# A change to a kernel

A Trainium2 kernel in raw Bass. Each change is traced through the code before it is run; then its result is given, and at the end why.

## The inputs

From the reference program:

~~~python
kernel_name = 'mk_adj_preln_d4_adj_r2_6fa247'
~~~

The reference program's inputs, by name, type and shape:

~~~text
x: float32 [128, 64, 256]
adj: bool [128, 64, 64]
L0_gnn_Wq: float32 [256, 256]
L0_gnn_bq: float32 [256]
L0_gnn_Wk: float32 [256, 256]
L0_gnn_bk: float32 [256]
L0_gnn_Wv: float32 [256, 256]
L0_gnn_bv: float32 [256]
L0_gnn_Wo: float32 [256, 256]
L0_gnn_bo: float32 [256]
L1_gnn_Wq: float32 [256, 256]
L1_gnn_Wk: float32 [256, 256]
L1_gnn_Wv: float32 [256, 256]
L1_gnn_Wo: float32 [256, 256]
L1_gnn_bo: float32 [256]
L2_gnn_W: float32 [4, 256, 256]
L2_gnn_bW: float32 [4, 256]
L2_gnn_attn: float32 [4, 256, 256]
L2_gnn_A_w: float32 [256, 1024]
L2_gnn_fc_w: float32 [256, 256]
L2_gnn_g1_w: float32 [256, 256]
L2_gnn_g2_w: float32 [256, 256]
L2_gnn_gbias: float32 [256]
L3_gnn_Wq: float32 [256, 256]
L3_gnn_Wk: float32 [256, 256]
L3_gnn_Wv: float32 [256, 256]
L3_gnn_Wo: float32 [256, 256]
L3_gnn_bo: float32 [256]
~~~

## The kernel

This version passes the check below. Parts that the changes do not touch are left out, as marked.

~~~python
from contextlib import ExitStack
import concourse.bass as bass
import numpy as np
from concourse import mybir
F32 = mybir.dt.float32
F32R = mybir.dt.float32r
BF16 = mybir.dt.bfloat16
U8 = mybir.dt.uint8
ALU = mybir.AluOpType
ACT = mybir.ActivationFunctionType
AX_X = mybir.AxisListType.X
P = 128
SQ = 64
D = 256
DC = D // P
NB = 4
TOK = NB * SQ
TT = TOK // P
H2 = 4
L2 = 3
LO = 32
RH = LO + H2
SLOTS = 2
EPS = 1e-5
MASKED = -1e30
ATT = [dict(layer=0, heads=8, mats=0, bias=1), dict(layer=1, heads=4, mats=4, bias=2),
       dict(layer=3, heads=4, mats=8, bias=3)]
HEADS_AT = [((0, 4), (1, 5), (3, 2), (6, 7)), ((0, 1), (3, 2)), ((0, 1), (3, 2))]
# ... lines 29 to 31 left out
SPLITS = [(M_W, R_WT, 4), (0, 0, 4), (4, 4, 4), (8, 8, 4), (M_A, R_AW, 4), (M_FG, R_FCT, 1), (M_G2, R_G2T, 1)]
# ... lines 33 to 60 left out
H_BANKS, O_BANKS, Y_BANKS = (0, 3), (2, 0), (2, 3)
E_BANKS, HEAD_BANKS, G_BANKS, HAT_BANKS = (2, 3, 0, 1), (3, 1), (0, 1), (3, 2)
ORDER = {
# ... lines 64 to 73 left out
    "dve": (48, (
# ... lines 75 to 77 left out
        0, 3, 1, 0, 1, 1, 0, 0, 2, 2)),
    "pool": (46, (
        0, 0, 0, 0, 1, 0, 1, 0, 0, 0, 0, 0, 0, 0, 1, 0, 0, 0, 0, 2, 0, 0, 3, 0, 0, 0, 1, 4, 0, 0, 0, 0, 3,
        1, 0, 0, 0, 0, 9, 0, 0, 0, 0, 0, 0, 4, 1, 0, 2, 0, 7, 2, 0, 4, 0, 2, 0, 0, 0, 0, 0, 7, 3, 0, 0, 2,
# ... lines 82 to 84 left out
class Counts:
    def __init__(self, i, keep=lambda x: x):
        self.once = keep(i + 1)
        self.before = None if isinstance(i, int) and i == 0 else keep(i * 16)
        self.two = [keep(i * 2 + (n + 1)) for n in range(2)]
        self.four = [keep(i * 4 + (n + 1)) for n in range(4)]
        self.six = [keep(i * 6 + (n + 1)) for n in range(6)]
        self.eight = [keep(i * 8 + (n + 1)) for n in range(8)]
        self.att = [keep(i * 3 + (n + 1)) for n in range(3)]
        self.dma = keep(i * 16 + 16)
        self.dma2 = keep(i * 32 + 32)
def build(nc, x_in, adjq_in, adjt_in, mats_in, cols_in, rows_in, cst_in, out):
    GROUPS = x_in.shape[0] // TOK
    ITERS = GROUPS // SLOTS
# ... lines 99 to 103 left out
    with ctx:
        def sb(name, shape, dt, scope=ctx):
            return scope.enter_context(nc.sbuf_tensor(name, shape, dt))
        def sem(name):
            return ctx.enter_context(nc.semaphore(name))
        WHI = sb("w_hi", [P, MATS, DC, D], F32R)
        WLO = sb("w_lo", [P, MATS, DC, D], F32R)
        ROWS = sb("bias_rows", [P, H2 * D], F32R)
        SELR = sb("sel_rows", [P, 4, P], F32R)
        CF = sb("consts", [P, P + SQ + 1 + H2], F32)
        STATIC = sb("static_masks", [P, 3, SQ], BF16)
        COLS = sb("bias_cols", [P, 12], F32)
        CVEC = sb("c_vec", [P, DC, H2], F32)
        UVEC = sb("u_vec", [P, 2, DC, RH], F32R)
        S0 = sb("s0", [RH, 1], F32)
        IDENT = CF[:, 0:P]
        EYE = CF[:, P:P + SQ]
        HALF = CF[:, P + SQ:P + SQ + 1]
        HEADS = CF[:, P + SQ + 1:P + SQ + 1 + H2]
        X, XN, HT, MASKA, MASKO, ADJ8, ADJT8, SMALL = ([] for _ in range(8))
# ... lines 124 to 132 left out
        STATS = [m[:, 0:12].rearrange("p (t c) -> p t c", t=TT) for m in SMALL]
        MV = [m[:, 12:16].rearrange("p (t c) -> p t c", t=TT) for m in SMALL]
        VE = [m[:, 16:18] for m in SMALL]
        RSTD = [m[:, 18:20] for m in SMALL]
        ROWMAX = [m[:, 20:36] for m in SMALL]
        ROWSUM = [m[:, 36:52] for m in SMALL]
        RECIP = [m[:, 52:68] for m in SMALL]
        scope = ExitStack()
        RAWM = sb("raw_mats", [P, RAW, DC, D], F32, scope)
        T1 = RAWM[:, R_WT:R_WT + H2, :, :]
        RAWR = sb("raw_rows", [P, H2 * D], F32, scope)
        RAWRH = HT[0][:, :, :, :].rearrange("p j c k -> p (j c k)")
        RAWC = sb("raw_consts", [P, CST], F32, scope)
        A1 = sb("attn_b", [P, DC, H2], F32, scope)
        S0M = sb("s0_matrix", [RH, H2], F32, scope)
        BPAD = sb("b_padded", [P, DC, RH], F32, scope)
        UPAD = sb("u_padded", [P, DC, RH], F32, scope)
# ... lines 150 to 164 left out
        WIDE, AT, F, RS, CT = ([] for _ in range(5))
# ... lines 166 to 172 left out
        PS = ctx.enter_context(nc.psum_tensor("ps", [P, 8, 512], F32))
        def bank(s, n):
            return PS[:, 4 * s + n, :]
        def o_view(s, c):
            return PS[:, 4 * s + O_BANKS[c]:4 * s + O_BANKS[c] + 2, 0:P].rearrange("p e (t q) -> p t e q", q=SQ)
        def e_view(s, part, oc, h):
            return WIDE[s][:, part, oc, :].rearrange("p (b h q) -> p b h q", h=H2, q=SQ)[:, :, h, :]
        def e_bank(s, b, oc):
            return bank(s, b)[:, oc * TOK:oc * TOK + TOK].rearrange("p (b q) -> p b q", q=SQ)
        def tanh_buf(s, t):
            return XN[s][:, :] if t == 0 else F[s][:, 0:512]
        ONCE = (["r_ps", "r_hi", "r_lo", "r4_ready", "hh_ready", "hl_ready",
                 "ha_sb", "x_ha", "hat_ps", "hat_hi", "hat_lo", "res2"])
        TWICE = ["diff", "gated", "s2_ps", "tanh", "at_f", "at_hi", "at_lo", "rs_ps", "rs_hi", "rs_lo", "g_ps", "gate_t", "masks"]
        FOUR = ["e_ps", "e_hi", "e_lo", "ah_ps", "ah_hi", "ah_lo", "hp_ps", "ct_hi", "ct_lo", "ha_mm"]
        NORM = ["bn", "var", "ve", "rstd", "xn_ready", "hT_ps", "hT_hi", "hT_lo"]
        ATTS = ["q_ps", "k_ps", "v_ps", "q_sb", "k_sb", "v_sb", "s_ps", "masked", "rowmax", "exp", "recip", "probs",
                 "pt_ps", "pt_sb", "o_ps", "oT_hi", "oT_lo", "y_ps", "res"]
        S = [{n: sem(f"{n}_{s}") for n in ONCE + TWICE + FOUR + NORM + ATTS + ["x_in", "adj_in", "adjT_in", "stored"]}
# ... lines 192 to 197 left out
        NORM_OF = (0, 1, 3, 2)
        def norm_count(a, v):
            return v.four[NORM_OF[a]]
        def units(a):
            first, blocks = ((0, 2), (4, 1), (6, 1))[a]
            return [(first + 2 * j + cj, 2 * j + cj, j, cj) for j in range(blocks) for cj in range(2)]
        def turned(a):
            us = units(a)
            return [us[0:2], us[2:4]] if len(us) == 4 else [us[0:1], us[1:2]]
        def norm_halves(a, v):
            return v.eight[2 * NORM_OF[a]:2 * NORM_OF[a] + 2]
        def att_steps(a):
            us = units(a)
            softmax = []
            for i in range(len(us) + 1):
                softmax += [("mask", a, u) for u in us[i:i + 1]] + [("max", a, u) for u in us[max(i - 1, 0):i]]
            return ([("bn", a, 0), ("bn", a, 1), ("stats", a, 0), ("norm", a, 0)] + [("masks", a, 0)] * (a == 0)
                    + [("turn", a, 0), ("turn", a, 1), ("q", a, 0), ("k", a, 0), ("v", a, 0)]
                    + [("scores", a, 0)] + softmax + [("soft", a, u) for u in us]
                    + [("pt", a, 0), ("pt", a, 1), ("heads", a, 0), ("pv", a, 0), ("pv", a, 1),
                       ("out", a, 0), ("out", a, 1)])
        L2_STEPS = ([("bn", L2, 0), ("bn", L2, 1), ("stats", L2, 0), ("norm", L2, 0), ("turn", L2, 0), ("turn", L2, 1),
                     ("r", L2, 0)] + [("e", L2, h) for h in range(H2)]
                    + [("h", L2, 0), ("s2", L2, 0), ("s2", L2, 1), ("a", L2, 0), ("a", L2, 1), ("ah", L2, 0), ("ah", L2, 1),
                       ("hp", L2, 0), ("hp", L2, 1), ("ha", L2, 0), ("hp", L2, 2), ("ha", L2, 1), ("hp", L2, 3),
                       ("hf", L2, 0), ("ha", L2, 2), ("ha", L2, 3), ("hf", L2, 1), ("hat", L2, 0), ("hat", L2, 1),
                       ("g", L2, 0), ("g", L2, 1), ("sum", L2, 0)])
        STEPS = att_steps(0) + att_steps(1) + L2_STEPS + att_steps(2)
        def passes(eng, step, order, unrolled=False):
            n = len(STEPS)
            lag, merge = order
            assert len(merge) == n and sum(merge) == n
            def turn(first, now, before):
                done = 0
                for k in range(n):
                    step(0, STEPS[k], now)
                    for done in range(done + 1, done + merge[k] + 1):
                        if done > lag:
                            step(1, STEPS[done - lag - 1], now)
                        elif not first:
                            step(1, STEPS[n - lag + done - 1], before)
# ... lines 239 to 244 left out
                    turn(False, Counts(i + 1, eng.snap), Counts(i, eng.snap))
            last = Counts(ITERS - 1)
            for k in range(n - lag, n):
                step(1, STEPS[k], last)
        def alone(eng):
            eng.sem_inc(setup["waited"], 1)
        @block.sync
        def _(sp):
            sp.dma_start(RAWC[:, :], cst_in).then_inc(cst_ready, 16)
            sp.dma_start(COLS[:, :], cols_in).then_inc(cst_ready, 16)
            sp.dma_start(RAWR[0:SQ, :], rows_in).then_inc(cst_ready, 16)
            for n in (4, 3, 5, 0, 1, 2, 6, 7):
                sp.dma_start(RAWM[:, 4 * n:4 * n + 4, :, :],
                             mats_in[4 * n:4 * n + 4, :, :].rearrange("m (c p) o -> p m c o", p=P)
                             ).then_inc(raw_sems[max(n - 2, 0)], 16)
            sp.wait_ge(setup["zeroed"], 1)
            def load_x(s, g):
                sp.dma_start(X[s][:, :].rearrange("p (t d) -> p t d", t=TT), x_v[:, g, :, :]).then_inc(S[s]["x_in"], 16)
            def load_adj(s, g):
                for half in range(2):
                    sp.dma_start(ADJ8[s][SQ * half:SQ * half + SQ, :], adjq_v[:, g, :]).then_inc(S[s]["adj_in"], 16)
            def load_adjT(s, g):
                for e in range(2):
                    sp.dma_start(ADJT8[s][SQ * e:SQ * e + SQ, :, e, :], adjt_v[e, :, g, :, :]
                                 ).then_inc(S[s]["adjT_in"], 16)
            for s in range(SLOTS):
                load_x(s, s)
                load_adj(s, s)
                load_adjT(s, s)
            def turn(s, g, gnext, now):
                if gnext is not None:
                    sp.wait_ge(S[s]["masks"], now.two[0])
                    alone(sp)
                    sp.wait_ge(S[s]["at_f"], now.two[1])
                    alone(sp)
                    load_adj(s, gnext)
                    load_adjT(s, gnext)
                sp.wait_ge(S[s]["res"], now.six[5])
                if gnext is not None:
                    alone(sp)
                    load_x(s, gnext)
                sp.dma_start(out_v[:, g, :, :], XN[s][:, :].rearrange("p (t d) -> p t d", t=TT)
                             ).then_inc(S[s]["stored"], 16)
            if ITERS > 1:
                with sp.Fori(0, ITERS - 1) as i:
                    now = Counts(i, sp.snap)
                    for s in range(SLOTS):
                        turn(s, sp.snap(i * SLOTS + s), sp.snap(i * SLOTS + SLOTS + s), now)
            for s in range(SLOTS):
                turn(s, GROUPS - SLOTS + s, None, Counts(ITERS - 1))
                sp.wait_ge(S[s]["stored"], 16 * ITERS)
        @block.gpsimd
        def _(pool):
            nc.gpsimd.memset(RAWR[SQ:P, :], 0.0).then_inc(setup["padded"], 1)
            pool.wait_ge(setup["padded"], 1)
            nc.gpsimd.memset(UPAD[:, :, :], 0.0)
            nc.gpsimd.memset(BPAD[:, :, :], 0.0)
            for s in range(SLOTS):
                last = nc.gpsimd.memset(ADJT8[s][:, :, :, :], 0.0)
            last.then_inc(setup["zeroed"], 1)
            def step(s, what, v):
                k, a, i = what
                sm = S[s]
                if k == "stats":
                    n = norm_count(a, v)
                    pool.wait_ge(sm["ve"], n)
                    nc.gpsimd.tensor_tensor(RSTD[s], VE[s], HALF.broadcast_to([P, TT]), ALU.pow
                                            ).then_inc(sm["rstd"], 1)
                elif k == "r":
                    pool.wait_ge(sm["r_lo"], v.once)
                    nc.gpsimd.tensor_tensor(
                        R4[s][:, :].rearrange("p (b h q) -> p b h q", h=H2, q=SQ),
                        RS[s][:, 0:TOK].bitcast(F32).rearrange("p (b q) -> p b q", q=SQ).unsqueeze(2).broadcast_to([P, NB, H2, SQ]),
                        HEADS.unsqueeze(1).unsqueeze(3).broadcast_to([P, NB, H2, SQ]), ALU.mult
                        ).then_inc(sm["r4_ready"], 1)
                elif k == "hat" and i == 0:
                    pool.wait_ge(sm["ha_sb"], v.once)
                    nc.gpsimd.tensor_tensor(X[s][:, :], X[s][:, :], F[s][:, 0:512], ALU.add).then_inc(sm["x_ha"], 1)
            pool.wait_ge(setup["consts"], 1)
            pool.wait_ge(setup["vec_ps"], 2)
            for s in range(SLOTS):
                last = nc.gpsimd.memset(RS[s][:, 0:TOK].bitcast(F32), 0.0)
            last.then_inc(setup["terms_zero"], 1)
            passes(pool, step, ORDER["pool"])
        @block.tensor
        def _(pe):
            def mm(o, lhsT, rhs, start, stop):
                return nc.tensor.matmul(o, lhsT, rhs, start=start, stop=stop, skip_group_check=True)
            def split3(o, terms, start=True, stop=True):
                n = 3 * len(terms)
                i = 0
                for lh, ll, rh, rl in terms:
                    for a, b in ((lh, rh), (lh, rl), (ll, rh)):
                        last = mm(o, a, b, start and i == 0, stop and i == n - 1)
                        i += 1
                return last
            bcol = COLS[:, 4:12].rearrange("p (h c) -> p h c", h=H2)
            pe.wait_ge(setup["consts"], 1)
            pe.wait_ge(raw_sems[1], 16)
            pe.wait_ge(raw_sems[3], 16)
            for h in range(H2):
                for oc in range(DC):
                    for c in range(DC):
                        last = mm(PS[:, h, oc * D:oc * D + D], RAWM[:, R_ATT + h, c, oc * P:oc * P + P],
                                  RAWM[:, R_WNAT + h, c, :], c == 0, c == DC - 1)
                last.then_inc(setup["t1_ps"], 1)
            for h in range(H2):
                for oc in range(DC):
                    for c in range(DC):
                        last = mm(PS[:, 4, oc * H2 + h:oc * H2 + h + 1], RAWM[:, R_ATT + h, c, oc * P:oc * P + P],
                                  bcol[:, h, c:c + 1], c == 0, c == DC - 1)
            last.then_inc(setup["vec_ps"], 1)
            for h in range(H2):
                pe.wait_ge(setup["t1_sb"], h + 1)
                for ic in range(DC):
                    for c in range(DC):
                        last = mm(PS[:, h, ic * D:ic * D + D], RAWM[:, R_WNAT + h, c, ic * P:ic * P + P],
                                  T1[:, h, c, :], c == 0, c == DC - 1)
                last.then_inc(setup["g_ps"], 1)
            pe.wait_ge(raw_sems[5], 16)
            for ic in range(DC):
                for c in range(DC):
                    last = mm(PS[:, 5, ic * D:ic * D + D], RAWM[:, R_FCNAT, c, ic * P:ic * P + P],
                              RAWM[:, R_G1T, c, :], c == 0, c == DC - 1)
            last.then_inc(setup["g_ps"], 1)
            pe.wait_ge(setup["vec_sb"], 1)
            for h in range(H2):
                for ic in range(DC):
                    for c in range(DC):
                        at = ic * H2 + h
                        mm(PS[:, 6, at:at + 1], T1[:, h, c, ic * P:ic * P + P], bcol[:, h, c:c + 1],
                           c == 0, c == DC - 1)
                        mm(PS[:, 7, at:at + 1], RAWM[:, R_WNAT + h, c, ic * P:ic * P + P], A1[:, c, h:h + 1],
                           c == 0, c == DC - 1)
            for c in range(DC):
                last = mm(PS[0:RH, 4, 0:H2], BPAD[:, c, :], A1[:, c, :], c == 0, c == DC - 1)
            last.then_inc(setup["vec_ps"], 1)
            pe.wait_ge(setup["consts"], 2)
            pe.wait_ge(setup["zeroed"], 1)
            pe.wait_ge(setup["w_lo"], len(SPLITS))
            pe.wait_ge(setup["g_lo"], H2 + 1)
            pe.wait_ge(setup["vec_sb"], 3)
            pe.wait_ge(setup["rows"], 4)
            def transposed_h(s, a, c, v):
                for t in range(TT):
                    if c == 0:
                        pe.wait_ge(S[s]["xn_ready"], norm_halves(a, v)[t])
                    last = nc.tensor.transpose(bank(s, H_BANKS[c])[:, t * P:t * P + P],
                                               XN[s][:, t * D + c * P:t * D + c * P + P], IDENT)
                last.then_inc(S[s]["hT_ps"], 1)
            def features_out(s, o, m, oc, halves=None):
                for c in range(DC):
                    if halves:
                        pe.wait_ge(S[s]["hT_hi"], halves[c])
                    mm(o, WHI[:, m, c, oc * P:oc * P + P], HT[s][:, 0, c, :], c == 0, False)
                    mm(o, WLO[:, m, c, oc * P:oc * P + P], HT[s][:, 0, c, :], False, False)
                for c in range(DC):
                    if halves:
                        pe.wait_ge(S[s]["hT_lo"], halves[c])
                    last = mm(o, WHI[:, m, c, oc * P:oc * P + P], HT[s][:, 1, c, :], False, c == DC - 1)
                return last
            def tokens_out(o, actT, t, m, bias=None, start=True, ready=(), halves=()):
                at = slice(t * P, t * P + P)
                for c in range(DC):
                    if ready and t == 0:
                        pe.wait_ge(ready[0], halves[c])
                    mm(o, actT(0, c)[:, at], WHI[:, m, c, :], start and c == 0, False)
                    mm(o, actT(0, c)[:, at], WLO[:, m, c, :], False, False)
                for c in range(DC):
                    if ready and t == 0:
                        pe.wait_ge(ready[1], halves[c])
                    last = mm(o, actT(1, c)[:, at], WHI[:, m, c, :], False, bias is None and c == DC - 1)
                if bias is not None:
                    last = mm(o, SELR[:, 1, :], ROWS[:, bias * D:bias * D + D], False, True)
                return last
            def att(s, k, a, i, v):
# ... lines 421 to 425 left out
                elif k in ("q", "k"):
                    b = 1 if k == "q" else 2
                    for oc in range(DC):
                        last = features_out(s, bank(s, b)[:, oc * TOK:oc * TOK + TOK], L["mats"] + b - 1, oc,
                                            norm_halves(a, v) if k == "q" and oc == 0 else None)
                    last.then_inc(sm[k + "_ps"], 1)
                elif k == "v":
                    for t in range(TT):
                        last = tokens_out(bank(s, 3)[:, t * D:t * D + D], lambda j, c: HT[s][:, j, c, :], t,
                                          L["mats"] + 2, 0 if a == 0 else None)
                    last.then_inc(sm["v_ps"], 1)
                elif k == "scores":
# ... lines 438 to 479 left out
            def l2(s, k, i, v):
                sm, n = S[s], v.once
                wide = lambda j, c: WIDE[s][:, j, c, :]
                ct = lambda h: (CT[s][:, 0, :], CT[s][:, 1, :]) if h % 2 == 0 else (AT[s][:, 0, 0, :], AT[s][:, 1, 0, :])
                if k == "turn":
                    transposed_h(s, L2, i, v)
# ... lines 486 to 494 left out
                    last.then_inc(sm["r_ps"], 1)
                elif k == "e":
                    if i == H2 - 1:
                        pe.wait_ge(sm["r_lo"], n)
                    for oc in range(DC):
                        last = features_out(s, bank(s, E_BANKS[i])[:, oc * TOK:oc * TOK + TOK], M_G + i, oc)
                    last.then_inc(sm["e_ps"], 1)
                elif k == "s2":
                    o = bank(s, 2 + i)
                    keys = lambda j, c: HT[s][:, j, c, i * P:i * P + P]
                    cols = slice(i * 512, i * 512 + 512)
                    if i == 0:
                        pe.wait_ge(sm["e_lo"], v.eight[1])
                        pe.wait_ge(sm["e_hi"], v.four[3])
                    for c in range(DC):
                        mm(o, keys(0, c), wide(0, c)[:, cols], c == 0, False)
                        mm(o, keys(1, c), wide(0, c)[:, cols], False, False)
                    for c in range(DC):
                        if i == 0:
                            pe.wait_ge(sm["e_lo"], v.eight[6 + c])
                        mm(o, keys(0, c), wide(1, c)[:, cols], False, False)
                    if i == 0:
                        pe.wait_ge(sm["r4_ready"], n)
                    mm(o, SELR[:, 3, :], R4[s][:, i * 512:i * 512 + 512], False, True
                       ).then_inc(sm["s2_ps"], 1)
                elif k == "a":
                    for j, part in enumerate(("at_hi", "at_lo")):
                        pe.wait_ge(sm[part], v.two[i])
                        last = mm(bank(s, i), SELR[:, 0, :], AT[s][:, j, i, :], j == 0, j == 1)
                    last.then_inc(sm["rs_ps"], 1)
                elif k == "ah":
                    for c in range(DC):
                        if i:
                            pe.wait_ge(sm["rs_lo"], v.two[c])
                        at = i * D + c * P
                        split3(bank(s, 2 * (1 - i) + c), [(CT[s][:, 0, at:at + P], CT[s][:, 1, at:at + P],
                                                           AT[s][:, 0, i, :], AT[s][:, 1, i, :])]
                               ).then_inc(sm["ah_ps"], 1)
                elif k == "hp":
                    part = lambda x: x.rearrange("p (b h q) -> p b h q", h=H2, q=SQ)[:, :, i, :]
                    if i == 0:
                        pe.wait_ge(sm["ah_lo"], v.four[1])
                    for oc in range(DC):
                        o = bank(s, HEAD_BANKS[i % 2])[:, oc * TOK:oc * TOK + TOK]
                        for c in range(DC):
                            if i == 0 and oc == 0:
                                pe.wait_ge(sm["ah_hi"], v.four[2 + c])
                            mm(o, WHI[:, M_W + i, c, oc * P:oc * P + P], part(wide(0, c)), c == 0, False)
                            mm(o, WLO[:, M_W + i, c, oc * P:oc * P + P], part(wide(0, c)), False, False)
                        mm(o, ROWS[:, i * D + oc * P:i * D + oc * P + P], part(RS[s][:, :]), False, False)
                        for c in range(DC):
                            if i == 0 and oc == 0:
                                pe.wait_ge(sm["ah_lo"], v.four[2 + c])
                            last = mm(o, WHI[:, M_W + i, c, oc * P:oc * P + P], part(wide(1, c)), False, c == DC - 1)
                    last.then_inc(sm["hp_ps"], 1)
                elif k == "ha":
                    hi, lo = ct(i)
                    tiles = [(t, c, c * TOK + t * P) for t in range(TT) for c in range(DC)]
                    pe.wait_ge(sm["ct_hi"], v.four[i])
                    for t, c, at in tiles:
                        mm(bank(s, 2)[:, t * D:t * D + D], hi[:, at:at + P], WHI[:, M_A + i, c, :],
                           i == 0 and t == 0 and c == 0, False)
                        mm(bank(s, 2)[:, t * D:t * D + D], hi[:, at:at + P], WLO[:, M_A + i, c, :], False, False)
                    pe.wait_ge(sm["ct_lo"], v.four[i])
                    for t, c, at in tiles:
                        last = mm(bank(s, 2)[:, t * D:t * D + D], lo[:, at:at + P], WHI[:, M_A + i, c, :],
                                  False, i == H2 - 1 and t == TT - 1 and c == DC - 1)
                    last.then_inc(sm["ha_mm"], 1)
                elif k == "hf":
                    o = bank(s, G_BANKS[i])
                    split3(o, [(HT[s][:, 0, c, i * P:i * P + P], HT[s][:, 1, c, i * P:i * P + P],
                                WHI[:, M_FG:M_FG + 2, c, :], WLO[:, M_FG:M_FG + 2, c, :]) for c in range(DC)],
                           stop=False)
                    mm(o[:, D:2 * D], SELR[:, 2, :], ROWS[:, 0:D], False, False)
                elif k == "hat":
                    if i == 0:
                        pe.wait_ge(sm["ha_sb"], n)
                    for t in range(TT):
                        last = nc.tensor.transpose(bank(s, HAT_BANKS[i])[:, t * P:t * P + P],
                                                   F[s][:, t * D + i * P:t * D + i * P + P], IDENT)
                    last.then_inc(sm["hat_ps"], 1)
                elif k == "g":
                    tokens_out(bank(s, G_BANKS[i])[:, D:2 * D], lambda j, c: CT[s][:, j, c * TOK:c * TOK + TOK], i,
                               M_G2, start=False, ready=(sm["hat_hi"], sm["hat_lo"]), halves=v.two).then_inc(sm["g_ps"], 1)
            def step(s, what, v):
                k, a, i = what
                if a == L2:
                    l2(s, k, i, v)
                else:
                    att(s, k, a, i, v)
            passes(pe, step, ORDER["pe"], unrolled=True)
        @block.scalar
        def _(act):
            fn = nc.scalar.activation
            act.wait_ge(cst_ready, 48)
            fn(CF[:, 0:P + SQ], RAWC[:, C_ID:C_ID + P + SQ], ACT.Copy)
            fn(CF[:, P + SQ:P + SQ + 1 + H2], RAWC[:, C_HALF:C_HALF + 1 + H2], ACT.Copy).then_inc(setup["consts"], 1)
            fn(STATIC[:, :, :], RAWC[:, C_STATIC:C_STATIC + 3 * SQ], ACT.Copy)
            fn(SELR[:, :, :], RAWC[:, C_ONES:C_ONES + 4 * P], ACT.Copy).then_inc(setup["consts"], 1)
            act.wait_ge(setup["padded"], 1)
            fn(RAWRH[:, :], RAWR[:, :], ACT.Copy).then_inc(setup["rows"], 1)
            def split_hi(first, last):
                for m, r, k in SPLITS[first:last]:
                    act.wait_ge(raw_sems[max(r // 4 - 2, 0)], 48 if r < R_WNAT else 16)
                    fn(WHI[:, m:m + k, :, :], RAWM[:, r:r + k, :, :], ACT.Copy).then_inc(setup["w_hi"], 1)
            split_hi(0, 1)
            act.wait_ge(setup["w_lo"], 1)
            for h in range(H2):
                act.wait_ge(setup["t1_ps"], h + 1)
                fn(T1[:, h, :, :], PS[:, h, :], ACT.Copy).then_inc(setup["t1_sb"], 1)
            split_hi(1, 4)
            for n in range(H2 + 1):
                act.wait_ge(setup["g_ps"], n + 1)
                m, b = (M_G + n, n) if n < H2 else (M_FG + 1, 5)
                fn(WHI[:, m, :, :], PS[:, b, :], ACT.Copy).then_inc(setup["g_hi"], 1)
            split_hi(4, len(SPLITS))
            act.wait_ge(setup["terms_zero"], 1)
            def h_hi(s, c, halves):
                act.wait_ge(S[s]["hT_ps"], halves[c])
                fn(HT[s][:, 0, c, :], bank(s, H_BANKS[c])[:, 0:TOK], ACT.Relu).then_inc(S[s]["hT_hi"], 1)
            def att(s, k, a, i, v):
                sm, n = S[s], v.att[a]
                if k == "turn":
                    h_hi(s, i, norm_halves(a, v))
                elif k == "q":
                    act.wait_ge(sm["q_ps"], n)
                    if a == 0:
                        for oc in range(DC):
                            last = fn(Q[s][:, oc, :], bank(s, 1)[:, oc * TOK:oc * TOK + TOK], ACT.Identity,
                                      bias=COLS[:, oc:oc + 1])
                    else:
                        last = fn(Q[s][:, :, :], bank(s, 1), ACT.Copy)
                    last.then_inc(sm["q_sb"], 1)
                elif k == "v":
                    act.wait_ge(sm["v_ps"], n)
                    fn(V[s][:, :, :], bank(s, 3), ACT.Copy).then_inc(sm["v_sb"], 1)
                elif k == "max":
                    u, m, j, cj = i
                    act.wait_ge(sm["rowmax"], v.eight[u])
                    for b in range(NB):
                        at, row = (cj * NB + b) * SQ, m * NB + b
                        p = PR[s][:, j, at:at + SQ]
                        last = fn(p, p, ACT.Exp, bias=ROWMAX[s][:, row:row + 1], accum_out=ROWSUM[s][:, row:row + 1])
                    last.then_inc(sm["exp"], 1)
                elif k == "pt":
                    act.wait_ge(sm["pt_ps"], v.six[2 * a + i])
                    us = turned(a)[i]
                    _, _, j, cj = us[0]
                    at = slice(cj * TOK, (cj + len(us)) * TOK)
                    fn(PTS[s][:, j, at], bank(s, 1 - i)[:, at], ACT.Copy).then_inc(sm["pt_sb"], 1)
                elif k == "pv":
                    act.wait_ge(sm["o_ps"], v.six[2 * a + i])
                    fn(OT[s][:, 0, i, :].rearrange("p (t e q) -> p t e q", t=TT, e=2), o_view(s, i), ACT.Copy
                       ).then_inc(sm["oT_hi"], 1)
            def l2(s, k, i, v):
                sm, n = S[s], v.once
                if k == "turn":
                    h_hi(s, i, norm_halves(L2, v))
# ... lines 653 to 658 left out
                elif k == "e":
                    act.wait_ge(sm["e_ps"], v.four[i])
                    for oc in range(DC):
                        last = fn(e_view(s, 0, oc, i), e_bank(s, E_BANKS[i], oc), ACT.Identity,
# ... lines 663 to 674 left out
                elif k == "ah":
                    for c in range(DC):
                        act.wait_ge(sm["ah_ps"], v.four[2 * i + c])
                        fn(WIDE[s][:, 0, c, i * 512:i * 512 + 512], bank(s, 2 * (1 - i) + c), ACT.Copy
                           ).then_inc(sm["ah_hi"], 1)
                elif k == "hp":
                    act.wait_ge(sm["hp_ps"], v.four[i])
                    if i >= 2:
                        act.wait_ge(sm["ha_mm"], v.four[i - 2])
                    fn(CT[s][:, 0, :] if i % 2 == 0 else AT[s][:, 0, 0, :], bank(s, HEAD_BANKS[i % 2]), ACT.Relu
                       ).then_inc(sm["ct_hi"], 1)
                elif k == "ha" and i == H2 - 1:
                    act.wait_ge(sm["ha_mm"], v.four[i])
                    fn(F[s][:, 0:512], bank(s, 2), ACT.Copy).then_inc(sm["ha_sb"], 1)
                elif k == "hat":
                    act.wait_ge(sm["hat_ps"], v.two[i])
                    at = slice(i * TOK, i * TOK + TOK)
# ... lines 692 to 696 left out
            def step(s, what, v):
                k, a, i = what
                if a == L2:
                    l2(s, k, i, v)
                else:
                    att(s, k, a, i, v)
            passes(act, step, ORDER["act"])
        @block.vector
        def _(dve):
            tt, ts, stt = nc.vector.tensor_tensor, nc.vector.tensor_scalar, nc.vector.scalar_tensor_tensor
            def lo_part(o, full, hi):
                return tt(o, full, hi.bitcast(F32), ALU.subtract)
            dve.wait_ge(setup["rows"], 1)
            tt(RAWR[:, :], RAWR[:, :], RAWRH[:, :].bitcast(F32), ALU.subtract).then_inc(setup["rows"], 1)
            dve.wait_ge(setup["rows"], 2)
            ts(RAWR[:, :], RAWR[:, :], RAWC[:, C_SELAB + 1:C_SELAB + 2], None, ALU.mult).then_inc(setup["rows"], 1)
            dve.wait_ge(setup["rows"], 3)
            stt(ROWS[:, :], RAWRH[:, :].bitcast(F32), RAWC[:, C_SELAB:C_SELAB + 1], RAWR[:, :], ALU.mult, ALU.add
                ).then_inc(setup["rows"], 1)
            def split_lo(first, last):
                for n in range(first, last):
                    m, r, k = SPLITS[n]
                    dve.wait_ge(setup["w_hi"], n + 1)
                    lo_part(WLO[:, m:m + k, :, :], RAWM[:, r:r + k, :, :], WHI[:, m:m + k, :, :]
                            ).then_inc(setup["w_lo"], 1)
# ... lines 722 to 730 left out
            for n in range(H2 + 1):
                dve.wait_ge(setup["g_hi"], n + 1)
                m, b = (M_G + n, n) if n < H2 else (M_FG + 1, 5)
                lo_part(WLO[:, m, :, :], PS[:, b, :].rearrange("p (c o) -> p c o", c=DC), WHI[:, m, :, :]
                        ).then_inc(setup["g_lo"], 1)
# ... lines 736 to 744 left out
            lo_part(UVEC[:, 1, :, :], UPAD[:, :, :], UVEC[:, 0, :, :])
            tt(S0M[:, :], PS[0:RH, 4, 0:H2], HEADS[0:RH, :], ALU.mult).then_inc(setup["vec_sb"], 1)
            dve.wait_ge(setup["vec_sb"], 2)
            nc.vector.reduce_sum(S0[:, :], S0M[:, :], AX_X).then_inc(setup["vec_sb"], 1)
            dve.wait_ge(setup["vec_sb"], 3)
            def x_ready(s, a, t, v):
                sm = S[s]
                if a == L2:
                    dve.wait_ge(sm["res"], v.six[2 + t])
                elif a == 0:
                    dve.wait_ge(sm["x_in"], v.dma)
                elif a == 1:
                    dve.wait_ge(sm["res"], v.six[t])
                else:
                    dve.wait_ge(sm["res2"], v.once)
            def bn(s, a, t, v):
                x_ready(s, a, t, v)
                nc.vector.bn_stats(STATS[s][:, t, :], X[s][:, t * D:t * D + D]).then_inc(S[s]["bn"], 1)
            def stats(s, a, v):
                sm, n = S[s], norm_count(a, v)
                dve.wait_ge(sm["bn"], norm_halves(a, v)[1])
                alone(dve)
                for t in range(TT):
                    last = nc.vector.bn_aggr(MV[s][:, t, :], STATS[s][:, t, :])
                last.then_inc(sm["var"], 1)
                dve.wait_ge(sm["var"], n)
                ts(VE[s], MV[s][:, :, 1], EPS, None, ALU.add).then_inc(sm["ve"], 1)
            def norm(s, a, v, before):
                if a == 0 and before is not None:
                    dve.wait_ge(S[s]["stored"], before)
                dve.wait_ge(S[s]["rstd"], norm_count(a, v))
                for t in range(TT):
                    ts(XN[s][:, t * D:t * D + D], X[s][:, t * D:t * D + D], MV[s][:, t, 0:1],
                       RSTD[s][:, t:t + 1], ALU.subtract, ALU.mult).then_inc(S[s]["xn_ready"], 1)
            def masks(s, v):
                sm = S[s]
                dve.wait_ge(sm["adj_in"], v.dma2)
                ts(MASKA[s][:, :], ADJ8[s][:, :], -1.0, -MASKED, ALU.add, ALU.mult).then_inc(sm["masks"], 1)
                dve.wait_ge(sm["masks"], v.two[0])
                tt(MASKO[s][:, :].rearrange("p (b k) -> p b k", b=NB), MASKA[s][:, :].rearrange("p (b k) -> p b k", b=NB),
                   EYE.unsqueeze(1).broadcast_to([P, NB, SQ]), ALU.max).then_inc(sm["masks"], 1)
            def h_lo(s, c, halves):
                dve.wait_ge(S[s]["hT_hi"], halves[c])
                stt(HT[s][:, 1, c, :], bank(s, H_BANKS[c])[:, 0:TOK], 0.0,
                    HT[s][:, 0, c, :].bitcast(F32), ALU.max, ALU.subtract).then_inc(S[s]["hT_lo"], 1)
            def att(s, k, a, i, v):
# ... lines 791 to 805 left out
                elif k == "k":
                    dve.wait_ge(sm["k_ps"], n)
                    if a == 0:
                        for oc in range(DC):
                            last = ts(K[s][:, oc, :], bank(s, 2)[:, oc * TOK:oc * TOK + TOK], COLS[:, 2 + oc:3 + oc],
                                      None, ALU.add)
                    else:
                        last = nc.vector.tensor_copy(K[s][:, :, :], bank(s, 2))
                    last.then_inc(sm["k_sb"], 1)
                elif k == "mask":
                    u, m, j, cj = i
                    at = slice(cj * TOK, cj * TOK + TOK)
                    dve.wait_ge(sm["s_ps"], v.eight[u])
                    if two and m == 3:
                        dve.wait_ge(sm["masks"], v.two[1])
                        mask = rows(MASKO[s][:, :])
                    elif two:
                        mask = STATIC[:, m:m + 1, :].broadcast_to([P, NB, SQ])
                    else:
                        mask = rows(MASKA[s][:, :])
                    stt(rows(PR[s][:, j, at]), rows(bank(s, m)[:, 0:TOK]), scale, mask, ALU.mult, ALU.add
                        ).then_inc(sm["masked"], 1)
                elif k == "max":
                    u, m, j, cj = i
                    dve.wait_ge(sm["masked"], v.eight[u])
                    nc.vector.reduce_max(ROWMAX[s][:, m * NB:m * NB + NB], rows(PR[s][:, j, cj * TOK:cj * TOK + TOK]),
                                         AX_X, negate=True).then_inc(sm["rowmax"], 1)
                elif k == "soft":
                    u, m, j, cj = i
                    p = rows(PR[s][:, j, cj * TOK:cj * TOK + TOK])
                    recip = RECIP[s][:, m * NB:m * NB + NB]
                    dve.wait_ge(sm["exp"], v.eight[u])
                    nc.vector.reciprocal(recip, ROWSUM[s][:, m * NB:m * NB + NB]).then_inc(sm["recip"], 1)
                    dve.wait_ge(sm["recip"], v.eight[u])
                    tt(p, p, recip.unsqueeze(2).broadcast_to([P, NB, SQ]), ALU.mult).then_inc(sm["probs"], 1)
                elif k == "pv":
                    dve.wait_ge(sm["oT_hi"], v.six[2 * a + i])
                    order = lambda x: x.rearrange("p (t e q) -> p t e q", t=TT, e=2)
                    lo_part(order(OT[s][:, 1, i, :]), o_view(s, i), order(OT[s][:, 0, i, :])).then_inc(sm["oT_lo"], 1)
                elif k == "out":
                    at = slice(i * D, i * D + D)
                    dve.wait_ge(sm["y_ps"], v.six[2 * a + i])
                    tt((XN if a == 2 else X)[s][:, at], bank(s, Y_BANKS[i])[:, 0:D], X[s][:, at], ALU.add
                       ).then_inc(sm["res"], 1)
            def l2(s, k, i, v):
                sm, n = S[s], v.once
                if k == "bn":
                    bn(s, L2, i, v)
                elif k == "stats":
                    stats(s, L2, v)
                elif k == "norm":
                    norm(s, L2, v, None)
                elif k == "turn":
                    h_lo(s, i, norm_halves(L2, v))
                elif k == "h":
                    dve.wait_ge(sm["hh_ready"], n)
                    stt(CT[s][:, 1, :], XN[s][:, :], 0.0, CT[s][:, 0, :].bitcast(F32), ALU.max, ALU.subtract
                        ).then_inc(sm["hl_ready"], 1)
                elif k == "r":
                    dve.wait_ge(sm["r_hi"], n)
                    stt(RS[s][LO:RH, 0:TOK], bank(s, 1)[LO:RH, 0:TOK], S0[LO:RH, :],
                        RS[s][LO:RH, 0:TOK].bitcast(F32), ALU.add, ALU.subtract).then_inc(sm["r_lo"], 1)
                elif k == "e":
                    dve.wait_ge(sm["e_hi"], v.four[i])
                    for oc in range(DC):
                        stt(e_view(s, 1, oc, i), e_bank(s, E_BANKS[i], oc), CVEC[:, oc, i:i + 1],
                            e_view(s, 0, oc, i).bitcast(F32), ALU.add, ALU.subtract).then_inc(sm["e_lo"], 1)
                elif k == "s2":
                    if i == 0:
                        dve.wait_ge(sm["adjT_in"], v.dma2)
                    dve.wait_ge(sm["tanh"], v.two[i])
                    seen = ADJT8[s][:, i, :, :].unsqueeze(2).broadcast_to([P, 2, H2, SQ])
                    view = tanh_buf(s, i).rearrange("p (e h q) -> p e h q", e=2, h=H2)
                    tt(view, view, seen, ALU.mult).then_inc(sm["at_f"], 1)
                elif k == "a":
                    dve.wait_ge(sm["at_hi"], v.two[i])
                    lo_part(AT[s][:, 1, i, :], tanh_buf(s, i), AT[s][:, 0, i, :]).then_inc(sm["at_lo"], 1)
                    dve.wait_ge(sm["rs_hi"], v.two[i])
                    at = slice(i * 512, i * 512 + 512)
                    lo_part(RS[s][32:SQ, at], bank(s, i)[32:SQ, :], RS[s][32:SQ, at]).then_inc(sm["rs_lo"], 1)
                elif k == "ah":
                    at = slice(i * 512, i * 512 + 512)
                    for c in range(DC):
                        dve.wait_ge(sm["ah_hi"], v.four[2 * i + c])
                        lo_part(WIDE[s][:, 1, c, at], bank(s, 2 * (1 - i) + c), WIDE[s][:, 0, c, at]
                                ).then_inc(sm["ah_lo"], 1)
                elif k == "hp":
                    dve.wait_ge(sm["ct_hi"], v.four[i])
                    hi, lo = ((CT[s][:, 0, :], CT[s][:, 1, :]) if i % 2 == 0 else (AT[s][:, 0, 0, :], AT[s][:, 1, 0, :]))
                    stt(lo, bank(s, HEAD_BANKS[i % 2]), 0.0, hi.bitcast(F32), ALU.max, ALU.subtract).then_inc(sm["ct_lo"], 1)
                elif k == "hat":
                    dve.wait_ge(sm["hat_hi"], v.two[i])
                    at = slice(i * TOK, i * TOK + TOK)
                    lo_part(CT[s][:, 1, at], bank(s, HAT_BANKS[i])[:, 0:TOK], CT[s][:, 0, at]).then_inc(sm["hat_lo"], 1)
                elif k == "g":
                    dve.wait_ge(sm["gate_t"], v.two[i])
                    diff = F[s][:, 512 + i * D:512 + i * D + D]
                    tt(diff, bank(s, G_BANKS[i])[:, 0:D], F[s][:, i * D:i * D + D], ALU.subtract).then_inc(sm["diff"], 1)
                    dve.wait_ge(sm["diff"], v.two[i])
                    stt(diff, XN[s][:, i * D:i * D + D], 1.0, diff, ALU.add, ALU.mult).then_inc(sm["gated"], 1)
                elif k == "sum":
                    dve.wait_ge(sm["x_ha"], n)
                    dve.wait_ge(sm["gated"], v.two[1])
                    stt(X[s][:, :], F[s][:, 512:1024], 0.5, X[s][:, :], ALU.mult, ALU.add).then_inc(sm["res2"], 1)
            def step(s, what, v):
                k, a, i = what
                if a == L2:
                    l2(s, k, i, v)
                else:
                    att(s, k, a, i, v)
            passes(dve, step, ORDER["dve"])
def kernel(**inputs):
    import concourse.bacc as bacc
    from concourse.bass_utils import run_bass_kernel_spmd
    a = {k: np.asarray(v) for k, v in inputs.items()}
    x, adj = a["x"], a["adj"]
    boards = x.shape[0]
    W = a["L2_gnn_W"]
    mats = ([a[f"L0_gnn_W{k}"].T for k in "qkvo"] + [a[f"L{n}_gnn_W{k}"] for n in (1, 3) for k in "qkvo"]
            + list(W) + [w.T for w in W] + [w.T for w in a["L2_gnn_attn"]]
            + list(a["L2_gnn_A_w"].T.reshape(H2, D, D))
            + [a["L2_gnn_fc_w"].T, a["L2_gnn_fc_w"], a["L2_gnn_g1_w"].T, a["L2_gnn_g2_w"].T])
    chunks = lambda b: b.reshape(-1, P).T
    cols = np.concatenate([chunks(a["L0_gnn_bq"]), chunks(a["L0_gnn_bk"]), chunks(a["L2_gnn_bW"])], axis=1)
    rows = np.zeros((SQ, H2 * D), np.float32)
    rows[[0, 1, 32]] = a["L2_gnn_bW"].reshape(-1)
    rows[2:4] = np.concatenate([a["L0_gnn_bv"], a["L0_gnn_bo"], a["L1_gnn_bo"], a["L3_gnn_bo"]])
    rows[4:6, 0:D] = a["L2_gnn_gbias"]
    arrays = {
        "x": x.reshape(-1, D),
        "adjq": adj.transpose(1, 0, 2),
        "adjt": adj.reshape(boards // 2, 2, SQ, SQ).transpose(1, 3, 0, 2),
        "mats": np.stack(mats), "cols": cols, "rows": rows, "board_consts": constants(),
    }
    nc = bacc.Bacc("TRN2", target_bir_lowering=False, num_devices=1)
    arrays = {k: np.ascontiguousarray(v) for k, v in arrays.items()}
    args = [nc.dram_tensor(k, v.shape, mybir.dt.from_np(v.dtype), kind="ExternalInput").ap() for k, v in arrays.items()]
    out = nc.dram_tensor("out", (boards * SQ, D), F32, kind="ExternalOutput").ap()
    build(nc, *args, out)
    r = run_bass_kernel_spmd(nc, [arrays], core_ids=[0])
    return r.results[0]["out"].reshape(boards, SQ, D)
~~~

## The check

Each version is built for the chip and then run in the instruction-level simulator with its race detector on. The run must end, and the outputs must be finite and agree with the reference within bounds. A version can fail by a data race, a semaphore race, a deadlock, NaN or inf, wrong values, a read of memory that it has not written, or a refusal by the build. The simulator fills memory that was never written with NaN and refuses most reads of bytes that still belong to an earlier tile.

## Change 1, to the kernel above

~~~diff
--- before.py
+++ after.py
@@ -317,9 +317,6 @@
                         RS[s][:, 0:TOK].bitcast(F32).rearrange("p (b q) -> p b q", q=SQ).unsqueeze(2).broadcast_to([P, NB, H2, SQ]),
                         HEADS.unsqueeze(1).unsqueeze(3).broadcast_to([P, NB, H2, SQ]), ALU.mult
                         ).then_inc(sm["r4_ready"], 1)
-                elif k == "hat" and i == 0:
-                    pool.wait_ge(sm["ha_sb"], v.once)
-                    nc.gpsimd.tensor_tensor(X[s][:, :], X[s][:, :], F[s][:, 0:512], ALU.add).then_inc(sm["x_ha"], 1)
             pool.wait_ge(setup["consts"], 1)
             pool.wait_ge(setup["vec_ps"], 2)
             for s in range(SLOTS):
@@ -894,6 +891,9 @@
                     hi, lo = ((CT[s][:, 0, :], CT[s][:, 1, :]) if i % 2 == 0 else (AT[s][:, 0, 0, :], AT[s][:, 1, 0, :]))
                     stt(lo, bank(s, HEAD_BANKS[i % 2]), 0.0, hi.bitcast(F32), ALU.max, ALU.subtract).then_inc(sm["ct_lo"], 1)
                 elif k == "hat":
+                    if i == 0:
+                        dve.wait_ge(sm["ha_sb"], n)
+                        tt(X[s][:, :], X[s][:, :], F[s][:, 0:512], ALU.add).then_inc(sm["x_ha"], 1)
                     dve.wait_ge(sm["hat_hi"], v.two[i])
                     at = slice(i * TOK, i * TOK + TOK)
                     lo_part(CT[s][:, 1, at], bank(s, HAT_BANKS[i])[:, 0:TOK], CT[s][:, 0, at]).then_inc(sm["hat_lo"], 1)
~~~

### Trace

1. Hunks.
   - Hunk 1 removes from the gpsimd `step` the branch `k == "hat" and i == 0`. It held one wait on `ha_sb`, one add `X += F[:, 0:512]`, and one increment of `x_ha`.
   - Hunk 2 puts the same wait, add and increment into the vector `l2`, at the head of `hat` for i = 0, before the wait on `hat_hi`. Buffers: X[s], F[s] columns 0 to 511. No PSUM bank, shape or index changes.

2. Names and operands. In the vector `l2`, `sm, n = S[s], v.once` binds `n`, so `dve.wait_ge(sm["ha_sb"], n)` waits for i+1, the value the removed `v.once` gave. `tt` is bound to `nc.vector.tensor_tensor`. X and F are SBUF slices of [128, 512] starting at partition 0, so both inputs start in one quadrant, and no PSUM operand is involved. The allocations of X and F are left out, but `sum` already gives the vector engine X[s] and F[s] with the same partitions. The operand form is legal.

3. Is F written before the new read? ACT at `ha` with i = 3 does `fn(F[s][:, 0:512], bank(s, 2), ACT.Copy).then_inc(sm["ha_sb"], 1)`. One increment per slot and iteration: 1 in iteration 0, 2 in iteration 1, ITERS in the last. The wait asks for 1, 2, ..., ITERS, and ACT is the only engine that increments it. The add therefore sees the finished copy.

4. Is X complete before the add? X comes from `out` with a = 1 on the vector engine, counted by `res`. The L2 `bn` steps wait `res` at `v.six[2 + t]`: 3 and 4 in iteration 0, 9 and 10 in iteration 1. Those waits precede `hat` on the same queue, so the read-after-write does not rely on vector program order, which the Trainium skill's VectorE page says is unsafe without a semaphore. The earlier readers of X are `bn` and `norm`; `norm` signals `xn_ready`, PE waits for it, and the chain through PE and ACT ends in `ha_sb`. The overwrite is ordered behind those reads.

5. Can the vector queue block itself? `ha_sb` needs `ha_mm` of 4, which needs `ct_lo` of all four heads from the vector `hp` steps. In STEPS every `hp` precedes `hat`, so these are already issued. The next wait of the same step, `hat_hi`, needs `hat_ps`, and PE issues that transpose only after `pe.wait_ge(sm["ha_sb"], n)`. The new wait thus demands nothing the queue did not already require at this point. Interleaved slot 1 steps sit before or after the whole step, so ORDER adds no new edge. No cycle arises.

6. Neighbours. `lo_part` after the add touches CT and an HAT bank, disjoint from X and F. `g` reads F columns i*D, which are not altered. `sum` waits `x_ha` at n and then reads and writes X; with the producer now on the same queue, is this read-after-write guarded? The increment is attached to the add itself, and `dve.wait_ge(sm["x_ha"], n)` stands in `sum`. It is guarded. `x_ha` still rises by exactly one per slot and iteration, from one engine.

7. Waits lost with the removed block. The gpsimd queue no longer waits for `ha_sb`. Did that order its later writes? Next on that queue for the slot is `stats` with a = 2, waiting `ve`. `ve` follows `bn`, which follows `res2`, which follows `sum`, hence `x_ha`, hence `ha_sb` on the vector queue. The RSTD write is behind that chain. R4 is rewritten in the next iteration after `r_lo`; the PE reads of R4 in `s2` precede `tanh`, `ha_mm` and `ha_sb`, so they lie before it too. The ordering is retained transitively.

8. Later overwriters. Is anything relying on gpsimd having finished reading F? ACT rewrites F in the next iteration only after PE scores that follow new `xn_ready` signals from the vector engine, which come after `sum`. The SP reload of X waits `res` at `v.six[5]`, after a = 2 `out`, itself after `res2`. Aliases of F in lines left out cannot be traced; uses following the next layer's normalisation remain behind `res2`.

9. Weighing. The arithmetic is the same fp32 add on another engine. The riskiest new access is the in-place write of X beside `sum`; it is closed by `dve.wait_ge(sm["x_ha"], n)`, and the F read by `dve.wait_ge(sm["ha_sb"], n)`. No fault was found in the printed lines; the forecast is that the version passes, only with more vector time.

Verdict before the run: it passes the check (chance of passing: 95 in 100).

### Result

The version passed the check.

## Why change 1 passed

A near version failed with a data race:

~~~text
PsumBankConflict: PSUM bank conflict (core 0): DVE READ(ps) and the earlier Activation READ(ps) both use PSUM bank 2, partitions 0-31, and nothing orders them: the earlier instruction is Activation instruction #114 and engine DVE is only synchronized with Activation instructions through #113.
Prior Instruction I-20621 : ACT Activation wait:S[ha_mm_0]>=4 out=[dt.float32@f0_set:[[1024, 128], [1, 512]]] in=[dt.float32@ps_set+1024:[[4096, 128], [1, 512]], 0, 1, 0] func=ActivationFunctionType.Copy  update:S[ha_sb_0]++1
[cut]
~~~

From that version to this one:

~~~diff
--- before.py
+++ after.py
@@ -565,5 +565,6 @@
                     mm(o[:, D:2 * D], SELR[:, 2, :], ROWS[:, 0:D], False, False)
                 elif k == "hat":
-                    pe.wait_ge(sm["ha_sb" if i == 0 else "x_ha"], n)
+                    if i == 0:
+                        pe.wait_ge(sm["ha_sb"], n)
                     for t in range(TT):
                         last = nc.tensor.transpose(bank(s, HAT_BANKS[i])[:, t * P:t * P + P],
@@ -892,6 +893,6 @@
                 elif k == "hat":
                     if i == 0:
-                        dve.wait_ge(sm["ha_mm"], v.four[H2 - 1])
-                        tt(X[s][:, :], bank(s, 2), X[s][:, :], ALU.add).then_inc(sm["x_ha"], 1)
+                        dve.wait_ge(sm["ha_sb"], n)
+                        tt(X[s][:, :], X[s][:, :], F[s][:, 0:512], ALU.add).then_inc(sm["x_ha"], 1)
                     dve.wait_ge(sm["hat_hi"], v.two[i])
                     at = slice(i * TOK, i * TOK + TOK)
~~~

The add could most easily have broken by meeting ACT's evacuation of the head sum. ACT runs `fn(F[s][:, 0:512], bank(s, 2), ACT.Copy)` after `ha_mm` reaches `v.four[i]` with i = 3, which is 4 in the first iteration, and increments `ha_sb` on completion. The passing add waits `dve.wait_ge(sm["ha_sb"], n)` and reads `F[s][:, 0:512]` in SBUF, so it starts after the copy and touches no PSUM bank.

The near version waited only for `ha_mm` and read `bank(s, 2)` itself. ACT and DVE were released by the same count, with nothing between them. The message names that pair: the ACT copy waiting `S[ha_mm_0]>=4` and updating `S[ha_sb_0]`, and a DVE read of bank 2.

The deciding rule is in the message and in the Trainium skill's PSUM page: two engines may not access one bank and quadrant at the same time, two reads included. The page measured ScalarE-read with VectorE-read as raising the collision error. So that near fault would matter on a chip too; this kernel's own chip behaviour is not run.

After the add, `sum` still waits `x_ha`, now incremented by the vector add itself.

The trace in hindsight. The forecast was right. Step 3 decided it: `ha_sb` rises once per slot and iteration, and the add waits for i+1, so the ACT copy is complete. Step 6 closes the X dependence through `x_ha`, and step 5 rules out a cycle.

The recounted `res` waits, 3 and 4, then 9 and 10, hold. Step 7 (the `tanh` link) and step 8 (who rewrites F, and its aliases) rest partly on left-out lines; the pass settles them for the simulator only. The trace never set out why the F copy is safer to read than bank 2, which the near version shows.

To carry over. When an add moves to the vector engine and its input exists both in a PSUM bank and in ScalarE's SBUF copy, check that the wait is on the copy's completion and not on the matmul count that also releases ScalarE, since two reads of one bank and quadrant collide.
